# A change to a kernel

A Trainium2 kernel in raw Bass. Each change is traced through the code before it is run; then its result is given, and at the end why.

## The inputs

From the reference program:

~~~python
kernel_name = 'mk_gnn_resnorm_d2_gnn_r64_6af5fe'
~~~

The reference program's inputs, by name, type and shape:

~~~text
x: float32 [512, 128]
src: int32 [16896]
dst: int32 [16896]
edge_type_3: int32 [16896]
edge_weight: float32 [16896]
L0_gnn_conv1_wih: float32 [512, 128]
L0_gnn_conv1_whh: float32 [512, 128]
L0_gnn_conv1_bih: float32 [512]
L0_gnn_conv1_bhh: float32 [512]
L0_gnn_conv1_wl: float32 [128, 128]
L0_gnn_conv1_bl: float32 [128]
L0_gnn_conv1_wr: float32 [128, 128]
L0_gnn_conv2_wih: float32 [512, 128]
L0_gnn_conv2_whh: float32 [512, 128]
L0_gnn_conv2_bih: float32 [512]
L0_gnn_conv2_bhh: float32 [512]
L0_gnn_conv2_wl: float32 [128, 128]
L0_gnn_conv2_bl: float32 [128]
L0_gnn_conv2_wr: float32 [128, 128]
L1_gnn_weight: float32 [3, 128, 128]
~~~

## The kernel

This version passes the check below. Parts that the changes do not touch are left out, as marked.

~~~python
from contextlib import ExitStack
import numpy as np
import concourse.bass as bass
from concourse import mybir
F32 = mybir.dt.float32
F16 = mybir.dt.float16
I32 = mybir.dt.int32
ACT = mybir.ActivationFunctionType
ALU = mybir.AluOpType
P = 128
H_SCALE = 2.0 ** 8
W_SCALE = 2.0 ** 7
G_SCALE = H_SCALE * W_SCALE
X_SCALE = 2.0 ** 4
# ... lines 15 to 20 left out
def build_program(nc, x, src, rel, turned_x, src_by_step, step_columns, src_cols, rel_cols, dst_cols, norm_cols,
                  bias_columns, turned_wih, turned_whh, turned_lin, bih, bhh, bl, rgcn_w, out):
    N, C = x.shape
    E = src.shape[0]
    T = E // N
    NR = rgcn_w.shape[0]
    K = N // P
    G = 4 * C
    HN = N // 2
    DIRECT = (1, 3, 8, 17)
    BY_ONEHOT = (0,) + DIRECT
    XS = len(BY_ONEHOT)
    DEEP = 5
# ... lines 34 to 52 stand in the diff
    code_table = nc.dram_tensor("code_table", (PT, P), F16, kind="Internal").ap()
    with ExitStack() as ctx:
        early, recurrent_only = ctx.enter_context(ExitStack()), ctx.enter_context(ExitStack())
        def sb_early(name, shape, dt):
            return early.enter_context(nc.sbuf_tensor(name, shape, dt))
        def sb_recurrent(name, shape, dt):
            return recurrent_only.enter_context(nc.sbuf_tensor(name, shape, dt))
        def sb(name, shape, dt):
            return ctx.enter_context(nc.sbuf_tensor(name, shape, dt))
        def sem(name):
            return ctx.enter_context(nc.semaphore(name))
        def pair(name):
            return [sem(f"{name}_{h}") for h in range(2)]
        gates = ctx.enter_context(nc.psum_tensor("gates", [P, 2, 2, 2 * HN], F32))
        work = ctx.enter_context(nc.psum_tensor("work", [P, 4, 512], F32))
        gate_bank = [gates[:, b // 2, b % 2, :] for b in range(4)]
        table_bank = [[gate_bank[2], gate_bank[3], work[:, 2, :], work[:, 3, :]],
                      [work[:, 0, :], work[:, 1, :], work[:, 3, :], gate_bank[2]]]
        sum_bank = [work[:, b, 0:HN] for b in (3, 2)]
        turned_bank = [work[:, b, 0:HN] for b in (1, 0)]
        whhT = [sb_early(f"whhT{l}", [P, G], F32) for l in range(2)]
        lin_in = sb_early("lin_in", [P, 4, C], F32)
        src_direct = sb_early("src_direct", [P, XS, N], I32)
        bias_in = sb_early("bias_in", [1, 2, 2, G], F32)
# ... lines 77 to 83 stand in the diff
        src_onehot = sb_recurrent("src_onehot", [P, XS, K, N], F16)
        x_hi = sb_recurrent("x_hi", [P, K, C], F16)
        x_lo = sb_recurrent("x_lo", [P, K, C], F16)
        xg_hi = sb_recurrent("xg_hi", [P, 2, N], F16)
        xg_lo = sb_recurrent("xg_lo", [P, 2, N], F16)
        act_g = sb_recurrent("act_g", [P, 2, HN], F32)
        act_if = sb_recurrent("act_if", [P, 2, 2 * HN], F32)
        act_o = sb_recurrent("act_o", [P, 2, HN], F32)
        tanh_c = sb_recurrent("tanh_c", [P, 2, HN], F32)
        prod_ig = sb_recurrent("prod_ig", [P, 2, HN], F32)
# ... lines 94 to 100 stand in the diff
        aggT = sb("aggT", [P, N], F32)
        x_nodes = sb("x_nodes", [P, K, C], F32)
        bias_parts = sb("bias_parts", [LO + 1, 2, G], F16)
# ... lines 104 to 107 left out
        bl2_rows = sb("bl2_rows", [P, C], F32)
        rgcn_sb = sb("rgcn_sb", [P, NR, C], F32)
        src_steps = sb("src_steps", [P, T, K], I32)
        src_edges = sb("src_edges", [P, GT], I32)
# ... lines 112 to 118 stand in the diff
        dst_f = sb("dst_f", [P, TILES], F32)
        ident = sb("ident", [P, P], F32)
        ident_scaled = sb("ident_scaled", [P, P], F16)
        mean_of_rows = sb("mean_of_rows", [P, P], F32)
        ones16 = sb("ones16", [LO + 1, P], F16)
# ... lines 124 to 131 stand in the diff
        wihT = [sb(f"wihT{l}", [P, G], F32) for l in range(2)]
        whh_hi = [sb(f"whh_hi{l}", [P, G], F16) for l in range(2)]
        whh_lo = [sb(f"whh_lo{l}", [P, G], F16) for l in range(2)]
        linT = sb("linT", [P, 4, C], F32)
        rows = sb("rows", [P, SLOTS, 2, G], F16)
        table_sb = rows[:, 0:K, :, :]
        h_full = sb("h_full", [P, 2, HN], F32)
        h_hi = sb("h_hi", [P, 2, HN], F16)
        h_lo = sb("h_lo", [P, 2, HN], F16)
        h1T = sb("h1T", [P, N], F32)
        y = sb("y", [P, K, C], F32)
# ... lines 143 to 146 left out
        rstd = sb("rstd", [P, K], F32)
        x2 = sb("x2", [P, K, C], F32)
# ... lines 149 to 156 stand in the diff
        x_loaded = sem("x_loaded")
        wih_loaded = [sem(f"wih_loaded{l}") for l in range(2)]
# ... lines 159 to 167 left out
        edges_loaded = sem("edges_loaded")
        code_computed = sem("code_computed")
# ... lines 170 to 173 left out
        iota_ready = sem("iota_ready")
# ... lines 175 to 185 left out
        x_gathered = [sem(f"x_gathered_{part}") for part in ("hi", "lo")]
# ... lines 187 to 197 left out
        rows_in = [sem(f"rows_in{s}") for s in range(SLOTS)]
# ... lines 199 to 213 left out
        x2_ready = sem("x2_ready")
# ... lines 215 to 217 left out
        turned_sum_done = sem("turned_sum_done")
        yT_ready = pair("yT_ready")
# ... lines 220 to 232 stand in the diff
        aggT_ready = sem("aggT_ready")
        agg_turned = sem("agg_turned")
# ... lines 235 to 251 stand in the diff
            return [(k, *half) for k, half in enumerate(halves)]
        def steps_done(l, t):
# ... lines 254 to 260 left out
        def _(sp):
            def store_chunk(l, k):
                sp.wait_ge(table_lo, l * K + k + 1)
                sp.dma_start(gate_table[l][k * P:(k + 1) * P, :],
                             table_sb[:, k, :, :].rearrange("p a g -> p (a g)")).then_inc(table_stored, 16)
            def load_src(e):
                sp.dma_start(src_direct[:, e, :], src_by_step[BY_ONEHOT[e], :].partition_broadcast(P)
                             ).then_inc(src_loaded_by[e], 16)
            sp.dma_start(xT[:, :], turned_x).then_inc(x_loaded, 16)
            load_src(0)
            sp.dma_start(bias_in[:, 0, 0, :], bih[0].rearrange("(a g) -> a g", a=1)).then_inc(bias_loaded[0], 16)
            sp.dma_start(bias_in_cols[:, :, :, :], bias_columns).then_inc(cols_loaded, 16)
            sp.dma_start(src_steps[:, :, :], step_columns).then_inc(src_loaded, 16)
            load_src(1)
            sp.dma_start(whhT[0][:, :], turned_whh[0]).then_inc(whh_loaded[0], 16)
# ... lines 276 to 278 left out
            sp.dma_start(lin_in[:, :, :], turned_lin).then_inc(lin_loaded, 16)
            for e in range(3, XS):
                load_src(e)
            sp.dma_start(wihT[1][:, :], turned_wih[1]).then_inc(wih_loaded[1], 16)
            sp.dma_start(whhT[1][:, :], turned_whh[1]).then_inc(whh_loaded[1], 16)
            sp.dma_start(bias_in[:, 1, 0, :], bih[1].rearrange("(a g) -> a g", a=1)).then_inc(bias_loaded[1], 16)
            sp.dma_start(bias_in[:, 1, 1, :], bhh[1].rearrange("(a g) -> a g", a=1)).then_inc(bias_loaded[1], 16)
            sp.dma_start(bl1_col[:, :], bl[0].rearrange("(p a) -> p a", a=1)).then_inc(bl_loaded, 16)
# ... lines 287 to 295 stand in the diff
            sp.dma_start(code_table, code_tiles[:, :]).then_inc(code_stored, 16)
# ... lines 297 to 304 stand in the diff
            for k in range(K):
                sp.wait_ge(msg_taken[k % 2], k // 2 + 1)
                sp.dma_start(msg_table[k * P:(k + 1) * P, :], table2_sb[:, k, :]).then_inc(msg_stored, 16)
            store_half(sp, 0)
            sp.wait_ge(result_stored, 32)
        @block.gpsimd
        def _(pool):
            pool.memset(ident[:, :], 0.0).then_inc(ident_ready, 1)
            pool.wait_ge(ident_ready, 1)
# ... lines 314 to 320 stand in the diff
                    (WX_SCALE, wihT[0], wih_hi[0], wih_hi_ready, wih_lo[0], wih_lo_ready),
                    (W_SCALE, whhT[0], whh_hi[0], whh_hi_ready, whh_lo[0], whh_lo_ready))):
                pool.wait_ge(high_ready, 1)
                pool.tensor_scalar(weights_scaled[n], whole[:, :], scale, None, op0=ALU.mult).then_inc(weights_ready, 1)
                pool.wait_ge(weights_ready, n + 1)
                pool.tensor_tensor(low[:, :], weights_scaled[n], high[:, :], ALU.subtract).then_inc(low_ready, 1)
            pool.wait_ge(src_loaded, 16)
            for turn, (l, t) in enumerate(fetched):
# ... lines 329 to 333 left out
                for k in range(K):
                    pool.indirect_dma_start(
                        rows[:, j * K + k, :, :].rearrange("p a g -> p (a g)"), None, gate_table[l],
                        bass.IndirectOffsetOnAxis(src_steps[:, t, k:k + 1], axis=0)
                        ).then_inc(rows_in[j * K + k], 16)
# ... lines 339 to 352 stand in the diff
            act.dma_start(wihT[0][:, :], turned_wih[0]).then_inc(wih_loaded[0], 16)
            act.dma_start(bias_in[:, 0, 1, :], bhh[0].rearrange("(a g) -> a g", a=1)).then_inc(bias_loaded[0], 16)
            act.dma_start(x_nodes[:, :, :], x.rearrange("(k p) c -> p k c", p=P)).then_inc(nodes_loaded, 16)
            act.preload_act_table(ACT.Sigmoid)
            def high_of_wih(l):
                act.wait_ge(wih_loaded[l], 16)
                act.activation(wih_hi[l][:, :], wihT[l][:, :], ACT.Copy, scale=WX_SCALE).then_inc(wih_hi_ready, 1)
            def high_of_x(nodes):
                act.activation(x_hi[:, :, :].rearrange("p k c -> p (k c)"), nodes, ACT.Copy, scale=X_SCALE
# ... lines 362 to 364 left out
            act.activation(src_direct16[:, 0, :], src_direct[:, 0, :], ACT.Copy).then_inc(src_cast[0], 1)
            act.wait_ge(whh_loaded[0], 16)
            act.activation(whh_hi[0][:, :], whhT[0][:, :], ACT.Copy, scale=W_SCALE).then_inc(whh_hi_ready, 1)
            act.wait_ge(nodes_loaded, 16)
            high_of_x(x_nodes[:, :, :].rearrange("p k c -> p (k c)"))
            def table_part(l, k):
                act.wait_ge(projected, l * K + k + 1)
                act.activation(table_sb[:, k, 0, :], table_bank[l][k], ACT.Copy).then_inc(table_hi, 1)
            for k in range(K):
                table_part(0, k)
            def tanh_of_cell(h, counted):
                act.wait_ge(c_ready[h], counted)
                act.activation(tanh_c[:, h, :], cell[:, h, :], ACT.Tanh).then_inc(tanh_ready[h], 1)
            def high_of_h(h, counted):
                act.wait_ge(h_full_ready[h], counted)
                act.activation(h_hi[:, h, :], h_full[:, h, :], ACT.Copy).then_inc(h_hi_ready[h], 1)
            def gates_i_f(h, counted):
                act.wait_ge(gates0[h], counted)
                act.activation(act_if[:, h, :], gates[:, h, 0, :], ACT.Sigmoid, scale=1 / G_SCALE).then_inc(if_ready[h], 1)
            def biased_i_f(l, h, counted, wanted):
                act.wait_ge(gates0[h], counted)
# ... lines 386 to 389 left out
            def gate_g(h, counted, bias):
                act.wait_ge(gates1[h], counted)
# ... lines 392 to 396 left out
            def take_x(l, e):
                act.wait_ge(x_gathered[0], l * XS + e + 1)
                act.activation(xg_hi[:, e % 2, :], work[:, 0, :], ACT.Copy).then_inc(xg_hi_ready, 1)
            act.wait_ge(cols_ready, 1)
            for l in range(2):
                take_x(l, 0)
                for t in range(T):
# ... lines 404 to 407 left out
                    if t > 0:
                        high_of_h(1, now - 1)
                        if t + 1 in DIRECT:
                            take_x(l, DIRECT.index(t + 1) + 1)
                    if l == 0 and t == DIRECT[1]:
                        act.wait_ge(lin_loaded, 16)
                        for a, scale in enumerate((1 / H_SCALE, 1.0) * 2):
# ... lines 415 to 420 stand in the diff
                        else:
                            gates_i_f(h, now)
# ... lines 423 to 433 left out
                def sage_relu(h):
                    act.wait_ge(sage_done, h + 1)
                    act.activation(h1T[:, h * HN:(h + 1) * HN], work[:, 2, h * HN:(h + 1) * HN], ACT.Relu,
                                   bias=bl1_col[:, :]).then_inc(h1T_ready, 1)
                if l == 0:
# ... lines 439 to 445 left out
                    high_of_x(gate_bank[3])
# ... lines 447 to 449 left out
            act.activation(yT[:, 0:HN], turned_bank[0], ACT.Copy).then_inc(yT_ready[0], 1)
# ... lines 451 to 455 left out
            act.wait_ge(ln, 2 * K + 4)
            for k in range(0, K, 2):
# ... lines 458 to 480 stand in the diff
                act.activation(aggT[:, h * HN:(h + 1) * HN], work[:, 1, h * HN:(h + 1) * HN], ACT.Relu
                               ).then_inc(aggT_ready, 1)
# ... lines 483 to 485 left out
        def _(dve):
            def split_whh(l):
                dve.wait_ge(whh_loaded[l], 16)
                dve.tensor_scalar(whh_hi[l][:, :], whhT[l][:, :], W_SCALE, None,
                                  op0=ALU.mult).then_inc(whh_hi_ready, 1)
                dve.wait_ge(whh_hi_ready, l + 1)
                dve.scalar_tensor_tensor(whh_lo[l][:, :], whhT[l][:, :], W_SCALE, whh_hi[l][:, :],
                                         op0=ALU.mult, op1=ALU.subtract).then_inc(whh_lo_ready, 1)
            def table_part(l, k):
                dve.wait_ge(table_hi, l * K + k + 1)
                dve.tensor_tensor(table_sb[:, k, 1, :], table_bank[l][k], table_sb[:, k, 0, :],
                                  ALU.subtract).then_inc(table_lo, 1)
            def low_of_wih(l):
                dve.wait_ge(wih_hi_ready, l + 1)
                dve.scalar_tensor_tensor(wih_lo[l][:, :], wihT[l][:, :], WX_SCALE, wih_hi[l][:, :],
                                         op0=ALU.mult, op1=ALU.subtract).then_inc(wih_lo_ready, 1)
            def low_of_x(l, nodes):
                dve.wait_ge(x_hi_ready, l + 1)
                dve.scalar_tensor_tensor(x_lo[:, :, :].rearrange("p k c -> p (k c)"), nodes, X_SCALE,
                                         x_hi[:, :, :].rearrange("p k c -> p (k c)"),
                                         op0=ALU.mult, op1=ALU.subtract).then_inc(x_lo_ready, 1)
            def take_x(l, e):
                dve.wait_ge(x_gathered[1], l * XS + e + 1)
                dve.tensor_copy(xg_lo[:, e % 2, :], work[:, 1, :]).then_inc(xg_lo_ready, 1)
# ... lines 510 to 518 left out
            def sum_bias(l):
                dve.wait_ge(bias_loaded[l], 32)
                dve.tensor_tensor(bias_sum[:, :], bias_in[:, l, 0, :], bias_in[:, l, 1, :],
                                  ALU.add).then_inc(bias_ready, 1)
# ... lines 523 to 526 left out
            def low_of_bias(l):
                dve.wait_ge(bias_ready, 3 * l + 2)
                dve.tensor_tensor(bias_parts[LO:LO + 1, l, :], bias_sum[:, :], bias_parts[0:1, l, :],
                                  ALU.subtract).then_inc(bias_ready, 1)
# ... lines 531 to 538 left out
            dve.tensor_tensor(bias_cols[:, :, :], bias_in_cols[:, :, 0, :], bias_in_cols[:, :, 1, :], ALU.add
                              ).then_inc(cols_ready, 1)
            dve.wait_ge(iota_ready, 3)
# ... lines 542 to 545 left out
            take_x(0, 0)
            cast_src(1)
# ... lines 548 to 557 stand in the diff
                                  work[:, 0, 0:NR * C], ALU.subtract).then_inc(centred_ready, 1)
            def new_h(h, counted):
                dve.wait_ge(tanh_ready[h], counted)
                dve.scalar_tensor_tensor(h_full[:, h, :], act_o[:, h, :], H_SCALE, tanh_c[:, h, :],
                                         op0=ALU.mult, op1=ALU.mult).then_inc(h_full_ready[h], 1)
            def low_of_h(h, counted):
                dve.wait_ge(h_hi_ready[h], counted)
                dve.tensor_tensor(h_lo[:, h, :], h_full[:, h, :], h_hi[:, h, :], ALU.subtract
                                  ).then_inc(h_lo_ready[h], 1)
# ... lines 567 to 576 stand in the diff
                dve.wait_ge(g_ready[h], now)
                dve.tensor_tensor(prod_ig[:, h, :], act_if[:, h, 0:HN], act_g[:, h, :], ALU.mult
                                  ).then_inc(ig_ready[h], 1)
            def new_cell(h, step):
                dve.wait_ge(ig_ready[h], step)
                dve.tensor_tensor(cell[:, h, :], prod_ig[:, h, :], prod_fc[:, h, :], ALU.add
                                  ).then_inc(c_ready[h], 1)
            def before_steps(l):
                if l == 1:
                    table_part(1, 0)
                    table_part(1, 1)
                    low_of_x(1, gate_bank[3])
# ... lines 589 to 591 left out
                    dve.wait_ge(code_loaded, 16 * BLOCKS)
            def beside_first_layer(t):
                if t in DIRECT[:-1]:
                    e = DIRECT.index(t) + 2
                    cast_src(e)
                    build_onehot(e)
                if t == 4:
# ... lines 599 to 606 stand in the diff
                    dve.scalar_tensor_tensor(msg_index[:, :], src_edges[:, :], float(NR), rel_edges[:, :],
# ... lines 608 to 613 stand in the diff
                    low_of_bias(1)
                elif t == 12:
                    dve.wait_ge(bl_loaded, 48)
                    dve.wait_ge(x_loaded, 16)
                    dve.tensor_scalar(xT_biased[:, :], xT[:, :], bl2_col[:, :], None, op0=ALU.add
                                      ).then_inc(residual_ready, 1)
                elif 13 <= t < 13 + K:
                    dve.wait_ge(nodes_loaded, 16)
                    dve.tensor_tensor(x_nodes[:, t - 13, :], x_nodes[:, t - 13, :], bl2_rows[:, :], ALU.add
                                      ).then_inc(residual_ready, 1)
                elif t == 17:
                    split_whh(1)
# ... lines 626 to 634 stand in the diff
                take_x(l, 1)
                low_of_h(0, l * T + 1)
                new_h(1, l * T + 1)
                for t in range(1, T):
                    now, step = l * T + t + 1, l * (T - 1) + t
                    low_of_h(1, step)
                    if t + 1 in DIRECT:
                        take_x(l, DIRECT.index(t + 1) + 1)
# ... lines 643 to 649 stand in the diff
                    new_h(0, now)
                    new_cell(1, step)
# ... lines 652 to 657 left out
            def statistics(which, summed, first, residual):
                for h in range(2):
                    chunks = (2 * h, 2 * h + 1)
                    dve.wait_ge(summed, first + h)
                    link(dve.tensor_tensor(y[:, 2 * h:2 * (h + 1), :], sum_bank[h].rearrange("p (k c) -> p k c", k=2),
                                           residual[:, 2 * h:2 * (h + 1), :], ALU.add))
# ... lines 664 to 673 left out
                link(dve.tensor_scalar(var_eps[:, :], mean_var[:, :, 1], EPS, None, op0=ALU.add))
# ... lines 675 to 677 left out
            def normalise(dest, ready):
                for k in range(K):
                    dve.tensor_scalar(dest[:, k, :], y[:, k, :], mean_var[:, k, 0:1], rstd[:, k:k + 1],
                                      op0=ALU.subtract, op1=ALU.mult).then_inc(ready, 1)
            dve.wait_ge(residual_ready, K + 1)
            statistics(0, sage_done, 3, x_nodes)
            for k in range(1, K, 2):
# ... lines 685 to 717 stand in the diff
        def _(pe):
            def add_bias(l, k, first=False, last=False):
                return pe.matmul(table_bank[l][k], ones16[:, :], bias_parts[:, l, :], start=first, stop=last,
                                 skip_group_check=True)
            def project(l, inT, k, first=False, last=False):
                return pe.matmul(table_bank[l][k], inT[:, k * P:(k + 1) * P], wihT[l][:, :], start=first, stop=last,
                                 skip_group_check=True)
# ... lines 725 to 728 left out
            keep_warm(work[:, 0, :], WARM)
            def gather_x(l, e):
                pe.wait_ge(onehot_built[e], 1)
                for part, x_part in enumerate((x_hi, x_lo)):
                    pe.wait_ge((x_hi_ready, x_lo_ready)[part], l + 1)
                    for k in range(K):
                        mm = pe.matmul(work[:, part, :], x_part[:, k, :], src_onehot[:, e, k, :], start=(k == 0),
                                       stop=(k == K - 1), skip_group_check=True)
                    mm.then_inc(x_gathered[part], 1)
            def gathered_part(l, e, h, b, last=False):
                for q, gate in enumerate(BANKS[b]):
                    for n, (w, x_part) in enumerate(((wih_hi, xg_hi), (wih_lo, xg_hi), (wih_hi, xg_lo))):
                        mm = pe.matmul(gates[:, h, b, q * HN:(q + 1) * HN], w[l][:, gate * P:(gate + 1) * P],
# ... lines 742 to 757 left out
            for k in range(K - 1):
                add_bias(0, k, last=True).then_inc(projected, 1)
            project(0, xT, K - 1, first=True)
            add_bias(0, K - 1, last=True).then_inc(projected, 1)
# ... lines 762 to 771 left out
            for l in range(2):
                hi, lo = whh_hi[l], whh_lo[l]
                def input_part(h, b):
                    for q, gate in enumerate(BANKS[b]):
                        for k in range(2):
                            for part in range(2):
                                mm = pe.matmul(gates[:, h, b, q * HN + k * P:q * HN + (k + 1) * P],
# ... lines 779 to 782 left out
                def products(h, b, weights, state, last=False):
                    for q, gate in enumerate(BANKS[b]):
                        for w in weights:
                            mm = pe.matmul(gates[:, h, b, q * HN:(q + 1) * HN], w[:, gate * P:(gate + 1) * P],
                                           state[:, h, :], start=False, stop=last and q == 1,
                                           skip_group_check=True)
# ... lines 789 to 796 left out
                for t in range(1, T):
# ... lines 798 to 825 left out
                    if l == 1 and t == 20:
                        pe.wait_ge(residual_ready, 1)
                        for h in range(2):
                            pe.matmul(turned_bank[h], linT[:, 3, :], h1T[:, h * HN:(h + 1) * HN], start=True, stop=False,
                                      skip_group_check=True)
# ... lines 831 to 834 left out
                def sage_node_major(h):
                    pe.wait_ge(h_full_ready[h], T * (l + 1))
                    for k in range(2):
                        mm = pe.matmul(sum_bank[h][:, k * P:(k + 1) * P], h_full[:, h, k * P:(k + 1) * P],
                                       linT[:, 2, :], start=False, stop=(k == 1), skip_group_check=True)
                    mm.then_inc(sage_done, 1)
                    pe.matmul(turned_bank[h], linT[:, 2, :], h_full[:, h, :], start=False, stop=True,
                              skip_group_check=True).then_inc(turned_sum_done, 1)
                def sage_turned(h):
                    pe.wait_ge(h_full_ready[h], T * (l + 1))
                    pe.matmul(work[:, 2, h * HN:(h + 1) * HN], linT[:, 0, :], h_full[:, h, :], start=False, stop=True,
                              skip_group_check=True).then_inc(sage_done, 1)
                if l == 0:
# ... lines 848 to 858 left out
                    def turn_x(h):
                        for k in (2 * h, 2 * h + 1):
                            mm = pe.transpose(gate_bank[3][:, k * P:(k + 1) * P], h1T[:, k * P:(k + 1) * P], ident[:, :])
                        mm.then_inc(x_turned, 1)
                    pe.wait_ge(h1T_ready, 1)
                    turn_x(0)
                    project(1, h1T, 0, last=True).then_inc(projected, 1)
                    sage_turned(1)
                    project(1, h1T, 1, last=True).then_inc(projected, 1)
                    pe.wait_ge(h1T_ready, 2)
                    turn_x(1)
                    project(1, h1T, 2, last=True).then_inc(projected, 1)
                    project(1, h1T, 3, last=True).then_inc(projected, 1)
# ... lines 872 to 874 left out
                    for k in range(K):
                        pe.matmul(sum_bank[k // 2][:, k % 2 * P:(k % 2 + 1) * P], h1T[:, k * P:(k + 1) * P], linT[:, 3, :],
                                  start=(k % 2 == 0), stop=False, skip_group_check=True)
# ... lines 878 to 881 left out
                else:
                    pe.wait_ge(o_ready[0], T * (l + 1))
                    keep_warm(gate_bank[0], WARM - 3)
                    sage_node_major(0)
                    keep_warm(gate_bank[0], 1)
                    sage_node_major(1)
                    keep_warm(gate_bank[3], 2)
            pe.wait_ge(centred_ready, 1)
            for k in range(K):
                pe.wait_ge(yT_ready[k // 2], 1)
                pe.matmul(gate_bank[k][:, 0:NR * C], yT[:, k * P:(k + 1) * P], rgcn_centred[:, :], start=True, stop=True
# ... lines 893 to 920 stand in the diff
                pe.wait_ge(msg_lo_ready, k + 1)
                add_messages(k, c % 2 * NM + first, end - first, msg_lo).then_inc(msg_free, 1)
            for h in range(2):
                pe.wait_ge(aggT_ready, h + 1)
                for k in range(2):
                    mm = pe.transpose(sum_bank[h][:, k * P:(k + 1) * P], aggT[:, h * HN + k * P:h * HN + (k + 1) * P],
                                      ident[:, :])
                mm.then_inc(agg_turned, 1)
_LSTM = ["wih", "whh", "bih", "bhh", "wl", "bl", "wr"]
_INS = (["x", "src", "dst", "edge_type_3", "edge_weight"]
# ... lines 931 to 968 left out
~~~

## The check

Each version is built for the chip and then run in the instruction-level simulator with its race detector on. The run must end, and the outputs must be finite and agree with the reference within bounds. A version can fail by a data race, a semaphore race, a deadlock, NaN or inf, wrong values, a read of memory that it has not written, or a refusal by the build. The simulator fills memory that was never written with NaN and refuses most reads of bytes that still belong to an earlier tile.

## Change 1, to the kernel above

~~~diff
--- before.py
+++ after.py
@@ -34,19 +34,20 @@
     SLOTS = DEEP * K
     fetched = [(l, t) for l in range(2) for t in range(1, T) if t not in DIRECT]
     TILES = E // P
-    NPE, NG = 4, 8
-    LAST_PE, LAST_G = (6, 6)
-    NM = NPE + NG
+    NM = 12
+    PE_TILES = (5, 5, 5, 4, 5, 4, 5, 5, 4, 5, 6)
+    NPE, NG = max(PE_TILES), NM - min(PE_TILES)
     GR = NM // 2
     LAST_GROUPS = ((0, 6), (6, 10), (10, 12))
     BLOCKS = TILES // NM
-    PT = (BLOCKS - 1) * NPE + LAST_PE
-    GT = (BLOCKS - 1) * NG + LAST_G
-    BATCH = 2 * NPE
-    PER_BANK = LAST_PE // 2
+    PE_FIRST = tuple(sum(PE_TILES[:c]) for c in range(BLOCKS + 1))
+    PT = PE_FIRST[BLOCKS]
+    GT = TILES - PT
+    EARLY_BLOCKS = 5
+    EARLY_TILES = PE_FIRST[EARLY_BLOCKS]
+    EARLY_PIECES, LATE_PIECES = 3, 2
     AHEAD = 4
-    NB = NR * K
-    assert C == P and TILES == PT + GT and N == G and NM == NB and NM <= SLOTS
+    assert C == P and TILES == BLOCKS * NM and len(PE_TILES) == BLOCKS and N == G and NM <= SLOTS
     gate_table = [nc.dram_tensor(f"gate_table{l}", (N, 2 * G), F16, kind="Internal").ap() for l in range(2)]
     msg_table = nc.dram_tensor("msg_table", (N, NR * C), F32, kind="Internal").ap()
     msg_rows = msg_table.rearrange("n (r c) -> (n r) c", c=C)
@@ -77,7 +78,7 @@
         bias_sum = sb_early("bias_sum", [1, G], F32)
         src_direct16 = sb_early("src_direct16", [P, XS, N], F16)
         early.close()
-        code_onehot = [sb("code_onehot0", [P, NB, BATCH * P], F16)]
+        pick_onehot = [sb("pick_onehot0", [P, K, EARLY_TILES * P], F16)]
         msg_hi = sb("msg_hi", [P, AHEAD, GR, C], F16)
         wih_hi = [sb_recurrent(f"wih_hi{l}", [P, G], F16) for l in (1, 0)][::-1]
         wih_lo = [sb_recurrent(f"wih_lo{l}", [P, G], F16) for l in range(2)]
@@ -94,7 +95,7 @@
         prod_fc = sb_recurrent("prod_fc", [P, 2, HN], F32)
         cell = sb_recurrent("cell", [P, 2, HN], F32)
         recurrent_only.close()
-        code_onehot.append(sb("code_onehot1", [P, NB, BATCH * P], F16))
+        pick_onehot.append(sb("pick_onehot1", [P, K, (PT - EARLY_TILES) * P], F16))
         msg_lo = sb("msg_lo", [P, AHEAD, GR, C], F16)
         edge_rows = sb("edge_rows", [P, 2, NG, C], F32)
         msg_full = sb("msg_full", [P, 2, GR, C], F32)
@@ -112,7 +113,9 @@
         rel_edges = sb("rel_edges", [P, GT], I32)
         msg_index = sb("msg_index", [P, GT], I32)
         src_tiles = sb("src_tiles", [PT, P], I32)
-        rel_tiles = sb("rel_tiles", [PT, P], I32)
+        rel_picked = sb("rel_picked", [P, PT], I32)
+        norm_scaled = sb("norm_scaled", [P, PT], F32)
+        pick_scale = sb("pick_scale", [P, NR, PT], F32)
         code_tiles = sb("code_tiles", [PT, P], F16)
         dst_edges = sb("dst_edges", [P, TILES], I32)
         norm_edges = sb("norm_edges", [P, TILES], F32)
@@ -124,8 +127,8 @@
         zeros16 = sb("zeros16", [P, 512], F16)
         node_iota_i = sb("node_iota_i", [P, N], I32)
         node_iota = sb("node_iota", [P, N], F16)
-        block_iota_i = sb("block_iota_i", [P, NB], I32)
-        block_iota = sb("block_iota", [P, NB], F32)
+        block_iota_i = sb("block_iota_i", [P, K], I32)
+        block_iota = sb("block_iota", [P, K], F32)
         xT = sb("xT", [P, N], F32)
         xT_biased = sb("xT_biased", [P, N], F32)
         rgcn_centred = sb("rgcn_centred", [P, NR * C], F32)
@@ -149,8 +152,11 @@
         yT = sb("yT", [P, N], F32)
         weights_scaled = [h1T[:, :], yT[:, :]]
         table2_sb = sb("table2_sb", [P, K, NR * C], F32)
-        table2_hi = sb("table2_hi", [P, K, NR * C], F16)
-        table2_lo = sb("table2_lo", [P, K, NR * C], F16)
+        x2_hi = sb("x2_hi", [P, K, C], F16)
+        x2_lo = sb("x2_lo", [P, K, C], F16)
+        rgcn_hi = sb("rgcn_hi", [P, NR * C], F16)
+        rgcn_lo = sb("rgcn_lo", [P, NR * C], F16)
+        picked = sb("picked", [P, 2, NPE * P], F16)
         dst_onehot = [rows[:, s // 2, s % 2, :] for s in range(2 * NM)]
         code = sb("code", [P, PT * P], F16)
         result = sb("result", [P, K, C], F32)
@@ -220,13 +226,21 @@
         msg_projected = sem("msg_projected")
         msg_taken = pair("msg_taken")
         msg_stored = sem("msg_stored")
-        table2_hi_ready = sem("table2_hi_ready")
-        table2_lo_ready = sem("table2_lo_ready")
+        x2_hi_ready = sem("x2_hi_ready")
+        x2_lo_ready = sem("x2_lo_ready")
+        rgcn_hi_ready = sem("rgcn_hi_ready")
+        rgcn_lo_ready = sem("rgcn_lo_ready")
+        scales_ready = sem("scales_ready")
+        x2_picked = sem("x2_picked")
+        picked_taken = sem("picked_taken")
+        multiplied = sem("multiplied")
+        first_relation = sem("first_relation")
+        second_relation = sem("second_relation")
+        relations_added = sem("relations_added")
         edge_rows_in = [[sem(f"edge_rows_in{b}_{n}") for n in range(NG)] for b in range(2)]
-        code_onehot_ready = sem("code_onehot_ready")
-        pe_gathered = sem("pe_gathered")
+        pick_onehot_ready = sem("pick_onehot_ready")
         msg_free = sem("msg_free")
-        msg_full_ready = sem("msg_full_ready")
+        rows_taken = sem("rows_taken")
         msg_hi_ready = sem("msg_hi_ready")
         msg_lo_ready = sem("msg_lo_ready")
         onehot_ready = sem("onehot_ready")
@@ -235,17 +249,21 @@
         result_ready = sem("result_ready")
         result_stored = sem("result_stored")
         def tiles_of(c):
-            by_pe = [(True, n) for n in range(LAST_PE if c == BLOCKS - 1 else NPE)]
-            by_pool = [(False, n) for n in range(NM - len(by_pe))]
-            return by_pe + by_pool if c else by_pool + by_pe
+            return [(True, n) for n in range(PE_TILES[c])] + [(False, n) for n in range(NM - PE_TILES[c])]
+        def pool_first(c):
+            return c * NM - PE_FIRST[c]
         def edge_column(c, m):
             by_pe, n = tiles_of(c)[m]
-            column = c * NPE + n if by_pe else PT + c * NG + n
+            column = PE_FIRST[c] + n if by_pe else PT + pool_first(c) + n
             return slice(column, column + 1)
-        def gathered(c, n):
-            return gate_bank[2 * (c % 2) + n // PER_BANK][:, n % PER_BANK * C:(n % PER_BANK + 1) * C]
-        def pe_tiles(c):
-            return PT if c == BLOCKS - 1 else (c + 1) * NPE
+        def slot_fills(c, n):
+            return sum(NM - PE_TILES[b] > n for b in range(c % 2, c + 1, 2))
+        def pick_parts(c):
+            half = (PE_TILES[c] + 1) // 2
+            return (0, half), (half, PE_TILES[c])
+        product_bank = [gate_bank[0], gate_bank[1], work[:, 0, :], work[:, 2, :], work[:, 3, :], gate_bank[2]]
+        def relation(n, r):
+            return product_bank[n][:, r * C:(r + 1) * C]
         def groups():
             halves = [(c, g * GR, (g + 1) * GR) for c in range(BLOCKS - 1) for g in range(2)]
             halves += [(BLOCKS - 1, *ends) for ends in LAST_GROUPS]
@@ -287,9 +305,8 @@
             sp.dma_start(bl2_col[:, :], bl[1].rearrange("(p a) -> p a", a=1)).then_inc(bl_loaded, 16)
             sp.dma_start(bl2_rows[:, :], bl[1].partition_broadcast(P)).then_inc(bl_loaded, 16)
             sp.dma_start(rgcn_sb[:, :, :], rgcn_w.rearrange("r i o -> i r o")).then_inc(rgcn_loaded, 16)
-            for buf, a in ((src_tiles, src), (rel_tiles, rel)):
-                sp.dma_start(buf[:, :], a[0:PT * P].rearrange("(t p) -> t p", p=P)).then_inc(edges_loaded, 16)
-            for buf, a in ((src_edges, src_cols[:, PT:]), (rel_edges, rel_cols[:, PT:]),
+            sp.dma_start(src_tiles[:, :], src[0:PT * P].rearrange("(t p) -> t p", p=P)).then_inc(edges_loaded, 16)
+            for buf, a in ((rel_picked, rel_cols[:, 0:PT]), (src_edges, src_cols[:, PT:]), (rel_edges, rel_cols[:, PT:]),
                            (dst_edges, dst_cols), (norm_edges, norm_cols)):
                 sp.dma_start(buf[:, :], a).then_inc(edges_loaded, 16)
             sp.wait_ge(code_computed, 1)
@@ -297,8 +314,8 @@
             sp.wait_ge(code_stored, 16)
             for c in range(BLOCKS):
                 sp.wait_ge(h_full_ready[0], T // 4 + 2 * c)
-                sp.dma_start(code[:, c * NPE * P:pe_tiles(c) * P],
-                             code_table[c * NPE:pe_tiles(c), :].rearrange("t p -> (t p)").partition_broadcast(P)
+                sp.dma_start(code[:, PE_FIRST[c] * P:PE_FIRST[c + 1] * P],
+                             code_table[PE_FIRST[c]:PE_FIRST[c + 1], :].rearrange("t p -> (t p)").partition_broadcast(P)
                              ).then_inc(code_loaded, 16)
             for k in range(K):
                 store_chunk(1, k)
@@ -314,7 +331,7 @@
             pool.affine_select(out=ident[:, :], in_=ident[:, :], compare_op=ALU.not_equal, fill=1.0, base=0,
                                pattern=[[-1, P]], channel_multiplier=1).then_inc(ident_ready, 1)
             pool.iota(node_iota_i[:, :], pattern=[[1, N]], base=0, channel_multiplier=0).then_inc(iota_ready, 1)
-            pool.iota(block_iota_i[:, :], pattern=[[P, NB]], base=0, channel_multiplier=1).then_inc(iota_ready, 1)
+            pool.iota(block_iota_i[:, :], pattern=[[P, K]], base=0, channel_multiplier=1).then_inc(iota_ready, 1)
             pool.wait_ge(iota_ready, 2)
             pool.tensor_copy(block_iota[:, :], block_iota_i[:, :]).then_inc(iota_ready, 1)
             for n, (scale, whole, high, high_ready, low, low_ready) in enumerate((
@@ -339,14 +356,12 @@
             pool.wait_ge(edge_ready, 2)
             pool.wait_ge(msg_stored, 16 * K)
             for c in range(BLOCKS):
-                if c >= 1:
-                    pool.wait_ge(pe_gathered, c * NPE)
-                for n in range(LAST_G if c == BLOCKS - 1 else NG):
+                for n in range(NM - PE_TILES[c]):
                     if c >= 2:
-                        pool.wait_ge(msg_full_ready, (c - 2) * NM + tiles_of(c - 2).index((False, n)) + 1)
+                        pool.wait_ge(rows_taken, pool_first(c - 2) + min(n + 1, NM - PE_TILES[c - 2]))
                     pool.indirect_dma_start(
                         edge_rows[:, c % 2, n, :], None, msg_rows,
-                        bass.IndirectOffsetOnAxis(msg_index[:, c * NG + n:c * NG + n + 1], axis=0)
+                        bass.IndirectOffsetOnAxis(msg_index[:, pool_first(c) + n:pool_first(c) + n + 1], axis=0)
                         ).then_inc(edge_rows_in[c % 2][n], 16)
         @block.scalar
         def _(act):
@@ -415,6 +430,9 @@
                             act.activation(linT[:, a, :], lin_in[:, a, :], ACT.Copy, scale=scale).then_inc(lin_ready, 1)
                     if l == 0 and t == DIRECT[3]:
                         high_of_wih(1)
+                    if l == 1 and t == DIRECT[2]:
+                        act.activation(rgcn_hi[:, :], rgcn_sb[:, :, :].rearrange("p r c -> p (r c)"), ACT.Copy,
+                                       scale=W_SCALE).then_inc(rgcn_hi_ready, 1)
                     def i_f(h):
                         if by_onehot:
                             biased_i_f(l, h, now, (GATE_I, GATE_F) if t > 0 else (GATE_I,))
@@ -458,23 +476,38 @@
                 act.wait_ge(msg_projected, k + 1)
                 act.activation(table2_sb[:, k, :], gate_bank[k][:, 0:NR * C], ACT.Copy, scale=rstd[:, k:k + 1]
                                ).then_inc(msg_taken[0], 1)
-            for k in range(K):
-                act.wait_ge(msg_taken[k % 2], k // 2 + 1)
-                act.activation(table2_hi[:, k, :], table2_sb[:, k, :], ACT.Copy).then_inc(table2_hi_ready, 1)
+            act.wait_ge(x2_ready, K)
+            act.activation(x2_hi[:, :, :].rearrange("p k c -> p (k c)"), x2[:, :, :].rearrange("p k c -> p (k c)"),
+                           ACT.Copy, scale=X_SCALE).then_inc(x2_hi_ready, 1)
+            def take_picked(c):
+                for h, (first, end) in enumerate(pick_parts(c)):
+                    act.wait_ge(x2_picked, 2 * c + h + 1)
+                    act.activation(picked[:, :, first * P:end * P], gates[:, h, :, 0:(end - first) * P], ACT.Copy
+                                   ).then_inc(picked_taken, 1)
+            act.wait_ge(scales_ready, NR + 1)
+            take_picked(0)
             for k, c, first, end in groups():
                 if k >= 2:
                     act.wait_ge(msg_lo_ready, k - 1)
-                for m in range(first, end):
-                    by_pe, n = tiles_of(c)[m]
+                tiles = tiles_of(c)[first:end]
+                for m, (by_pe, n) in enumerate(tiles):
+                    if first == GR and m == GR // 2 and c + 1 < BLOCKS:
+                        take_picked(c + 1)
                     if by_pe:
-                        act.wait_ge(pe_gathered, pe_tiles(c))
+                        act.wait_ge(multiplied, PE_FIRST[c] + n + 1)
+                        act.activation(msg_full[:, k % 2, m, :], relation(n, 0), ACT.Copy,
+                                       scale=pick_scale[:, 0, edge_column(c, first + m)]).then_inc(first_relation, 1)
                     else:
-                        act.wait_ge(edge_rows_in[c % 2][n], 16 * (c // 2 + 1))
-                    act.activation(msg_full[:, k % 2, m - first, :], gathered(c, n) if by_pe else edge_rows[:, c % 2, n, :],
-                                   ACT.Copy, scale=norm_edges[:, edge_column(c, m)]).then_inc(msg_full_ready, 1)
+                        act.wait_ge(edge_rows_in[c % 2][n], 16 * slot_fills(c, n))
+                        act.activation(msg_full[:, k % 2, m, :], edge_rows[:, c % 2, n, :], ACT.Copy,
+                                       scale=norm_edges[:, edge_column(c, first + m)]).then_inc(rows_taken, 1)
                 if k >= AHEAD:
                     act.wait_ge(msg_free, k - AHEAD + 1)
-                act.wait_ge(msg_full_ready, c * NM + end)
+                last_by_pe, last = tiles[-1]
+                if not last_by_pe:
+                    act.wait_ge(rows_taken, pool_first(c) + last + 1)
+                if first == 0:
+                    act.wait_ge(relations_added, PE_FIRST[c + 1])
                 act.activation(msg_hi[:, k % AHEAD, 0:end - first, :], msg_full[:, k % 2, 0:end - first, :], ACT.Copy).then_inc(msg_hi_ready, 1)
             act.wait_ge(msg_free, len(groups()))
             for h in range(2):
@@ -548,10 +581,14 @@
             build_onehot(1)
             dve.wait_ge(ident_ready, 2)
             dve.tensor_scalar(ident_scaled[:, :], ident[:, :], G_SCALE, None, op0=ALU.mult).then_inc(ident16_ready, 1)
-            def build_code(batch, b):
-                first, end = batch * BATCH * P, min((batch + 1) * BATCH, PT) * P
-                dve.tensor_scalar(code_onehot[batch % 2][:, b, 0:end - first], code[:, first:end], block_iota[:, b:b + 1],
-                                  None, op0=ALU.is_equal).then_inc(code_onehot_ready, 1)
+            def build_pick(late, n):
+                pieces = LATE_PIECES if late else EARLY_PIECES
+                tiles = (PT - EARLY_TILES if late else EARLY_TILES)
+                piece, b = divmod(n, K)
+                first, end = piece * tiles // pieces * P, (piece + 1) * tiles // pieces * P
+                base = EARLY_TILES * P if late else 0
+                dve.tensor_scalar(pick_onehot[late][:, b, first:end], code[:, base + first:base + end], block_iota[:, b:b + 1],
+                                  None, op0=ALU.is_equal).then_inc(pick_onehot_ready, 1)
             def centre_weights():
                 dve.wait_ge(mean_ready, 1)
                 dve.tensor_tensor(rgcn_centred[:, :], rgcn_sb[:, :, :].rearrange("p r c -> p (r c)"),
@@ -567,10 +604,10 @@
             def first_cell(h):
                 dve.wait_ge(g_ready[h], l * T + 1)
                 dve.tensor_tensor(cell[:, h, :], act_if[:, h, 0:HN], act_g[:, h, :], ALU.mult).then_inc(c_ready[h], 1)
-            def build_codes(blocks):
+            def build_picks(blocks):
                 if l == 1:
                     for b in blocks:
-                        build_code(0, b)
+                        build_pick(0, b)
             def products(h, now):
                 dve.wait_ge(if_ready[h], now)
                 dve.tensor_tensor(prod_fc[:, h, :], act_if[:, h, HN:], cell[:, h, :], ALU.mult)
@@ -599,8 +636,7 @@
                     dve.tensor_copy(node_iota[:, :], node_iota_i[:, :])
                 elif t == 5:
                     dve.wait_ge(edges_loaded, 96)
-                    dve.scalar_tensor_tensor(code_tiles[:, :], rel_tiles[:, :], float(N), src_tiles[:, :],
-                                             op0=ALU.mult, op1=ALU.add).then_inc(code_computed, 1)
+                    dve.tensor_copy(code_tiles[:, :], src_tiles[:, :]).then_inc(code_computed, 1)
                 elif t == 6:
                     dve.tensor_copy(dst_f[:, :], dst_edges[:, :]).then_inc(edge_ready, 1)
                 elif t == 7:
@@ -608,6 +644,9 @@
                                              op0=ALU.mult, op1=ALU.add).then_inc(edge_ready, 1)
                 elif t == 9:
                     sum_bias(1)
+                elif t == 9:
+                    dve.tensor_scalar(norm_scaled[:, :], norm_edges[:, 0:PT], 1 / (X_SCALE * W_SCALE), None, op0=ALU.mult
+                                      ).then_inc(scales_ready, 1)
                 elif t == 10:
                     high_of_bias(1)
                 elif t == 11:
@@ -626,9 +665,13 @@
                     low_of_wih(1)
                 elif t == 22:
                     centre_weights()
+                elif 24 <= t < 24 + NR:
+                    dve.wait_ge(scales_ready, 1)
+                    dve.scalar_tensor_tensor(pick_scale[:, t - 24, :], rel_picked[:, :], float(t - 24), norm_scaled[:, :],
+                                             op0=ALU.is_equal, op1=ALU.mult).then_inc(scales_ready, 1)
             for l in range(2):
                 before_steps(l)
-                build_codes(range(0, 6))
+                build_picks(range(0, 6))
                 first_cell(0)
                 first_cell(1)
                 new_h(0, l * T + 1)
@@ -643,7 +686,11 @@
                     if l == 0:
                         beside_first_layer(t)
                     elif t in DIRECT:
-                        build_codes(range(*((6, 8), (8, 10), (10, 12), (12, 12))[DIRECT.index(t)]))
+                        build_picks(range(*((6, 8), (8, 10), (10, 12), (12, 12))[DIRECT.index(t)]))
+                        if t == DIRECT[3]:
+                            dve.wait_ge(rgcn_hi_ready, 1)
+                            dve.scalar_tensor_tensor(rgcn_lo[:, :], rgcn_sb[:, :, :].rearrange("p r c -> p (r c)"), W_SCALE,
+                                                     rgcn_hi[:, :], op0=ALU.mult, op1=ALU.subtract).then_inc(rgcn_lo_ready, 1)
                     products(0, now)
                     new_cell(0, step)
                     products(1, now)
@@ -685,33 +732,43 @@
                 dve.wait_ge(msg_projected, k + 1)
                 dve.tensor_scalar(table2_sb[:, k, :], gate_bank[k][:, 0:NR * C], rstd[:, k:k + 1], None,
                                   op0=ALU.mult).then_inc(msg_taken[1], 1)
-            for k in range(K):
-                dve.wait_ge(table2_hi_ready, k + 1)
-                dve.tensor_tensor(table2_lo[:, k, :], table2_sb[:, k, :], table2_hi[:, k, :],
-                                  ALU.subtract).then_inc(table2_lo_ready, 1)
-            for k, c, first, end in groups():
+                if k == 1:
+                    normalise(x2, x2_ready)
+            dve.wait_ge(x2_hi_ready, 1)
+            dve.scalar_tensor_tensor(x2_lo[:, :, :].rearrange("p k c -> p (k c)"), x2[:, :, :].rearrange("p k c -> p (k c)"),
+                                     X_SCALE, x2_hi[:, :, :].rearrange("p k c -> p (k c)"), op0=ALU.mult, op1=ALU.subtract
+                                     ).then_inc(x2_lo_ready, 1)
+            def build_dst(k, c, first, end):
                 if k >= AHEAD:
                     dve.wait_ge(msg_free, k - AHEAD + 1)
                 for m in range(first, end):
                     dve.tensor_scalar(dst_onehot[c % 2 * NM + m], node_iota[:, :], dst_f[:, edge_column(c, m)], None,
                                       op0=ALU.is_equal).then_inc(onehot_ready, 1)
-                    batch = (c + 3) // 2
-                    if c == 0:
-                        if m >= GR:
-                            build_code(1, m)
-                    elif m % 2 == 0 and batch * BATCH < PT:
-                        if c % 2 == 1 and m == 0:
-                            dve.wait_ge(pe_gathered, (c + 1) * NPE)
-                        build_code(batch, m // 2 + (NB // 2 if c % 2 == 0 else 0))
-                if k == 0:
-                    for n in range(NB // 2):
-                        dve.wait_ge(edge_rows_in[0][n], 16)
-                        build_code(1, n)
+            def add_relation(c, k, n, r):
+                counted = PE_FIRST[c] + n + 1
+                if r == 1:
+                    dve.wait_ge(first_relation, counted)
+                else:
+                    dve.wait_ge(second_relation, counted)
+                dve.scalar_tensor_tensor(msg_full[:, k % 2, n, :], relation(n, r), pick_scale[:, r, edge_column(c, n)],
+                                         msg_full[:, k % 2, n, :], op0=ALU.mult, op1=ALU.add
+                                         ).then_inc((second_relation, relations_added)[r - 1], 1)
+            build_dst(*groups()[0])
+            for k, c, first, end in groups():
+                if k < 4:
+                    for n in range(2 * k, 2 * k + 2):
+                        build_pick(1, n)
+                if k + 1 < len(groups()):
+                    build_dst(*groups()[k + 1])
+                if first == 0:
+                    add_relation(c, k, 0, 1)
+                    for n in range(1, PE_TILES[c]):
+                        add_relation(c, k, n, 1)
+                        add_relation(c, k, n - 1, 2)
+                    add_relation(c, k, PE_TILES[c] - 1, 2)
                 dve.wait_ge(msg_hi_ready, k + 1)
                 dve.tensor_tensor(msg_lo[:, k % AHEAD, 0:end - first, :], msg_full[:, k % 2, 0:end - first, :],
                                   msg_hi[:, k % AHEAD, 0:end - first, :], ALU.subtract).then_inc(msg_lo_ready, 1)
-            normalise(x2, x2_ready)
-            dve.wait_ge(x2_ready, K)
             statistics(1, agg_turned, 1, x2)
             normalise(result, result_ready)
         @block.tensor
@@ -893,28 +950,43 @@
                           ).then_inc(msg_projected, 1)
             pe.matmul(work[:, 1, :], zeros16[:, 0:P], zeros16[:, :], start=True, stop=False, skip_group_check=True)
             keep_warm(work[:, 0, :], 2 * WARM)
-            pe.wait_ge(table2_lo_ready, K)
-            def gather(c):
-                pe.wait_ge(code_onehot_ready, (c // 2 + 1) * NB)
-                tiles = pe_tiles(c) - c * NPE
-                for n in range(tiles):
-                    column = (c * NPE + n) % BATCH * P
-                    for b in range(NB):
-                        r, k = divmod(b, K)
-                        for part, table in enumerate((table2_hi, table2_lo)):
-                            mm = pe.matmul(gathered(c, n), code_onehot[c // 2 % 2][:, b, column:column + P],
-                                           table[:, k, r * C:(r + 1) * C], start=(n % PER_BANK == 0 and b == 0 and part == 0),
-                                           stop=(n in (PER_BANK - 1, tiles - 1) and b == NB - 1 and part == 1), skip_group_check=True)
-                    mm.then_inc(pe_gathered, 1)
+            pe.wait_ge(x2_lo_ready, 1)
+            pe.wait_ge(rgcn_lo_ready, 1)
+            def pick(c):
+                late = c >= EARLY_BLOCKS
+                pe.wait_ge(pick_onehot_ready, K * (EARLY_PIECES + (LATE_PIECES if late else 0)))
+                if c >= 1:
+                    pe.wait_ge(relations_added, PE_FIRST[c - 1] + 2)
+                for h, ends in enumerate(pick_parts(c)):
+                    first, end = ((PE_FIRST[c] - (EARLY_TILES if late else 0) + n) * P for n in ends)
+                    for part, x2_part in enumerate((x2_hi, x2_lo)):
+                        for k in range(K):
+                            mm = pe.matmul(gates[:, h, part, 0:end - first], x2_part[:, k, :], pick_onehot[late][:, k, first:end],
+                                           start=(k == 0), stop=(k == K - 1))
+                    mm.then_inc(x2_picked, 1)
+            def multiply(c):
+                for n in range(PE_TILES[c]):
+                    if n in (0, pick_parts(c)[1][0]):
+                        pe.wait_ge(picked_taken, 2 * c + (1 if n == 0 else 2))
+                    if n == 0 and c >= 1:
+                        pe.wait_ge(relations_added, PE_FIRST[c])
+                    for i, (part, w) in enumerate(((0, rgcn_hi), (0, rgcn_lo), (1, rgcn_hi))):
+                        mm = pe.matmul(product_bank[n][:, 0:NR * C], picked[:, part, n * P:(n + 1) * P], w[:, :],
+                                       start=(i == 0), stop=(i == 2))
+                    mm.then_inc(multiplied, 1)
             def add_messages(k, slot, count, part):
                 for m in range(count):
                     mm = pe.matmul(work[:, 1, :], part[:, k % AHEAD, m, :], dst_onehot[slot + m], start=False, stop=False,
                                    skip_group_check=True)
                 return mm
-            gather(0)
+            pick(0)
+            multiply(0)
             for k, c, first, end in groups():
-                if first == 0 and c + 1 < BLOCKS:
-                    gather(c + 1)
+                if c + 1 < BLOCKS:
+                    if first == 0:
+                        pick(c + 1)
+                    else:
+                        multiply(c + 1)
                 pe.wait_ge(onehot_ready, c * NM + end)
                 pe.wait_ge(msg_hi_ready, k + 1)
                 add_messages(k, c % 2 * NM + first, end - first, msg_hi)
~~~

### Trace

1. The diff, in order.
   - Constants: `PE_TILES` of 11 entries, `NPE, NG`, `PE_FIRST`, `PT`, `GT`, early and late pick sizes, a new assert.
   - SBUF: `code_onehot` becomes `pick_onehot` (two buffers); `rel_tiles` becomes `rel_picked`; `norm_scaled` and `pick_scale` are added; `block_iota` shrinks to K columns; `table2_hi/lo` give way to `x2_hi/lo`, `rgcn_hi/lo`, `picked`.
   - Semaphores: thirteen new ones, among them `scales_ready`, `x2_picked`, `picked_taken`, `multiplied`, `relations_added`, `rows_taken`; five removed.
   - Helpers: `tiles_of`, `pool_first`, `slot_fills`, `pick_parts`, `product_bank`, `relation`.
   - SP: edge loads and code broadcasts by `PE_FIRST`. Pool: shorter iota, gathers waiting on `rows_taken`.
   - ACT: `rgcn_hi`, `x2_hi`, `take_picked`, new group loop.
   - DVE: `build_pick`, plain copy into `code_tiles`, a `norm_scaled` branch, `pick_scale` branches, `rgcn_lo`, `x2_lo`, `build_dst`, `add_relation`.
   - PE: `pick` and `multiply` replace `gather`.

2. Sizes. The old assert had `NM == NB` with NM = 4 + 8 = 12 and `NB = NR * K`. `N == G` and `G = 4 * C`, with C = P = 128, give N = 512 and K = 4, so NR = 3. The old constants give PT = 10·4 + 6 = 46 and GT = 10·8 + 6 = 86, so TILES = 132, E = 16896 and T = 33. BLOCKS = 132 // 12 = 11.

3. New constants. `PE_TILES` sums to 5+5+5+4+5+4+5+5+4+5+6 = 53, so PT = 53 and GT = 79. It has 11 entries, and 11·12 = 132, so the assert holds. EARLY_TILES = 24, late tiles = 29. NPE = 6, NG = 12 − 4 = 8.

4. Space. `pick_onehot0` is 4·24·128·2 = 24576 bytes per partition, equal to the old 12·8·128·2. `pick_onehot1` is 4·29·128·2 = 29696, up 5120, over the recurrent region. `code` grows by 7·128·2 = 1792. The `x2`, `rgcn` and `picked` buffers hold 2048 + 1536 + 3072 = 6656 against 6144. The full total cannot be formed, since allocations are left out; no overflow is shown.

5. Loads. Does `dve.wait_ge(edges_loaded, 96)` still mean all six loads? One `src_tiles` load plus five in the loop (`rel_picked`, `src_edges`, `rel_edges`, `dst_edges`, `norm_edges`) gives 6·16 = 96. It covers `rel_picked` and `norm_edges` as well.

6. Codes. `dve.tensor_copy(code_tiles[:, :], src_tiles[:, :])` converts node numbers of at most 511 to fp16, which are exact, and still increments `code_computed` once, as SP's `sp.wait_ge(code_computed, 1)` needs. The broadcasts of block c cover tiles PE_FIRST[c] to PE_FIRST[c+1]; the last ends at 53.

7. The `norm_scaled` write. In `beside_first_layer(t)` the chain reads `elif t == 9:` / `sum_bias(1)`, followed at once by another `elif t == 9:` / `dve.tensor_scalar(norm_scaled[:, :], ...).then_inc(scales_ready, 1)`. Can the second arm ever run? Both belong to the one chain that begins at `if t == 4:`. At t = 9 Python takes the first arm and skips the rest; at any other t the test is false. The call is therefore never traced: no instruction writes `norm_scaled`, and that increment of `scales_ready` is not in the program.

8. Who else increments `scales_ready`? It is a new semaphore, so lines untouched by the diff cannot name it. In the diff, the only other increments are on the three `pick_scale` instructions, at t = 24, 25, 26 (`24 <= t < 24 + NR`, NR = 3).

9. Is that branch reached? `for t in range(1, T)` runs 1 to 32, and for l = 0 calls `beside_first_layer(t)`. At t = 24 none of the arms shown earlier match: `13 <= t < 13 + K` ends at 16, and 17 and 22 are single values. The arm emits, on the DVE queue:
   - `dve.wait_ge(scales_ready, 1)`
   - then the `scalar_tensor_tensor` with `.then_inc(scales_ready, 1)`.

   The semaphore is 0. The first increment that exists sits behind this very wait on the same in-order queue. The value never leaves 0 and the wait never passes.

10. What follows. DVE has traced `low_of_h(1, step)` for t = 24 but not `products(0, now)` or `new_cell(0, step)`. ACT's `tanh_of_cell` then waits on `c_ready`, and PE, at t = 25, on `o_ready[1]`. SP is in the code loop on `h_full_ready[0]` or beyond it at `table_lo`. All queues stop. A DMA or another engine cannot release DVE.

11. ACT's later `act.wait_ge(scales_ready, NR + 1)` asks for 4, while at most 3 increments exist; it would be a second stop. Since the `scalar_tensor_tensor` never starts, the unwritten `norm_scaled` is never read, so the unwritten-memory fault stands behind the hang.

12. Could an earlier fault come first in layer 0? Before t = 24 the changed instructions are the loads, the iotas, the code copy and the code broadcasts. `block_iota` is written from `block_iota_i` after `pool.wait_ge(iota_ready, 2)`, and DVE waits `iota_ready` 3. `pick_onehot0` has the old buffer's place and size and is first written at l = 1, past the stall. Nothing here races.

13. The later PE work, briefly. Could `pick` overwrite products still unread? `pick(c)` waits `relations_added` ≥ PE_FIRST[c − 1] + 2, so tiles 0 and 1 of the previous block, in gate banks 0 and 1, are finished. Bank 2 is a product bank only for n = 5, which occurs only in the last block. `multiply` rewrites the gate banks after `picked_taken`. Those steps close, though they are never reached.

14. Forecast. The certain fault, on every schedule, is the DVE wait at l = 0, t = 24 on a semaphore whose first increment was lost to the duplicated `elif t == 9`. Nothing printed fails ahead of it. The run is expected to hang: a deadlock.

Verdict before the run: it deadlocks (chance of passing: 2 in 100).

### Result

The version deadlocked.

~~~text
DeadlockException: Deadlock detected!
simulate(): machine quiescent with 64 timeline(s) still parked — deadlock:
  core 0 I-107: parked on SemWait { wait: SyncWait { sync_type: semaphore, id: 195, ant_name: Some("h_full_ready_0"), wait_mode: sem_ge_imm, wait_value: Some(26), wait_reg: None }, receive_overhead_ns: 0 }
  core 0 I-1668: parked on SemWait { wait: SyncWait { sync_type: semaphore, id: 189, ant_name: Some("c_ready_0"), wait_mode: sem_ge_imm, wait_value: Some(25), wait_reg: None }, receive_overhead_ns: 8 }
  core 0 I-3444: parked on SemWait { wait: SyncWait { sync_type: semaphore, id: 218, ant_name: Some("scales_ready"), wait_mode: sem_ge_imm, wait_value: Some(1), wait_reg: None }, receive_overhead_ns: 7 }
[cut]
~~~

## Trying a fix

Steps 7 and 9 found it: I-3444 is the `dve.wait_ge(scales_ready, 1)` at t = 24; I-1668, `c_ready_0` at 25, and I-107, `h_full_ready_0` at 26, starve behind it. The message is cut there. The repair must make the `norm_scaled` arm reachable, after `edges_loaded`; t = 8 is free.

~~~diff
--- before.py
+++ after.py
@@ -645,5 +645,5 @@
                 elif t == 9:
                     sum_bias(1)
-                elif t == 9:
+                elif t == 8:
                     dve.tensor_scalar(norm_scaled[:, :], norm_edges[:, 0:PT], 1 / (X_SCALE * W_SCALE), None, op0=ALU.mult
                                       ).then_inc(scales_ready, 1)
~~~

At t = 8 no other arm of the chain matches, and DVE has already passed `edges_loaded` at t = 5, so `norm_edges` is there. `scales_ready` reaches 1 before t = 24 and 4 after t = 26, which also meets the wait of ACT for `NR + 1`. No space is added. The remaining risk is a second fault in the pick, multiply and relation code that the stall hid; its counts and bank reuse close on recount. Chance of passing: 93 in 100.

The patched version passed the check.

The run confirms that the arm at t = 8 is emitted and that nothing behind the stall fails the check; the patched version was not run on a chip. The patch cures the fault: the missing write and increment now exist, no wait is added or loosened, and no part of the change is given up. The same two lines could also stand under `sum_bias(1)` in the first arm at t = 9, or in an arm at t = 23.

## Why change 1 failed

The rule comes from the code: in one Python `if`/`elif` chain a repeated test never runs its second arm, so what that arm would issue is not in the program. Before the change each test in this chain was distinct, and nothing waited on `scales_ready`.

A chip would hang too (not run): the Trainium skill's page "Debugging Trainium Hangs" names unsatisfiable semaphore waits as a cause, and the VectorE queue is strict FIFO.

The trace in hindsight. The forecast was right. Step 7 found the unreachable arm, and steps 8 and 9 turned it into a hang by counting the remaining increments.

Step 10 left open whether SP was "in the code loop on `h_full_ready[0]` or beyond it at `table_lo`"; the parked wait for 26 puts it in the loop, since `T // 4 + 2 * c` is 8 + 18 at c = 9. Its claim that ACT waits on `c_ready` is borne out by the wait for 25.

Step 11's ACT wait for 4 against 3 increments is a second stop. The patched version has neither that shortage nor the unwritten `norm_scaled`, since t = 8 supplies both the write and the missing increment. Step 4 rested on left-out allocations and said so; the patched version, which allocates the same buffers, settles the space doubt. Its pass also bears out step 13, whose code the failing version never reached.

To carry over. When a change adds an `elif` arm to a per-step chain, check that no earlier arm is already true for the same step. Then count each new semaphore's increments that are really emitted and can run before its first wait has passed; those behind that wait on the same in-order queue cannot.
